# A change to a kernel

A Trainium2 kernel in Tile for eight cores. Each change is traced through the code before it is run; then its result is given, and at the end why.

## The inputs

From the reference program:

~~~python
kernel_name = 'mk_flamingo_gated_d1_seqx_r8_1472a2'
~~~

The reference program's inputs, by name, type and shape, before any split over the cores:

~~~text
x: bfloat16 [4, 256, 256]
ctx_2048: bfloat16 [4, 1601, 256]
g_xattn: bfloat16 [1]
g_ffn: bfloat16 [1]
L0_xattn_Wq: bfloat16 [256, 256]
L0_xattn_bq: bfloat16 [256]
L0_xattn_Wkv: bfloat16 [256, 512]
L0_xattn_bkv: bfloat16 [512]
L0_xattn_Wp: bfloat16 [256, 256]
L0_xattn_bp: bfloat16 [256]
L0_ffn_router_w: bfloat16 [64, 256]
L0_ffn_gate_up_proj: bfloat16 [64, 128, 256]
L0_ffn_down_proj: bfloat16 [64, 256, 64]
L0_ffn_shared_gate_w: bfloat16 [64, 256]
L0_ffn_shared_up_w: bfloat16 [64, 256]
L0_ffn_shared_down_w: bfloat16 [256, 64]
L0_ffn_shared_expert_gate_w: bfloat16 [1, 256]
~~~

## The kernel

This version passes the check below.

~~~python
import math
import concourse.bass as bass
import concourse.tile as tile
from concourse import mybir
f32 = mybir.dt.float32
bf16 = mybir.dt.bfloat16
f16 = mybir.dt.float16
ALU = mybir.AluOpType
ACT = mybir.ActivationFunctionType
AX = mybir.AxisListType
PSUM = bass.MemoryType.PSUM
RG = [list(range(8))]
NCH = 51
QB = 256
NQB = 4
MAGIC = 12582912.0
LN255 = math.log(255.0)
PAD = -30000.0
LEAD = 15
AXES = ("core_a", "core_b", "hbm")
def input_shard_spec():
    return {
        "L0_ffn_gate_up_proj": (AXES, None, None),
        "L0_ffn_down_proj": (AXES, None, None),
    }
def kernel(tc, ins, outs):
    nc = tc.nc
    ET = mybir.EngineType
    from contextlib import ExitStack
    with ExitStack() as es:
        cp = es.enter_context(tc.tile_pool(name="const", bufs=1))
        wk = es.enter_context(tc.tile_pool(name="work", bufs=2))
        pp = es.enter_context(tc.tile_pool(name="ps", bufs=1, space=PSUM))
        with tc.manual_schedule(engines={ET.PE, ET.Activation, ET.DVE, ET.Pool}):
            body(tc, nc, ins, outs, cp, wk, pp)
def body(tc, nc, ins, outs, cp, wk, pp):
    out = outs[0][:, :, :].flatten_outer_dims()
    x = ins["x"][:, :, :].flatten_outer_dims()
    ctx = ins["ctx_2048"][:, :, :].flatten_outer_dims()
    def ps2(shape=(128, 1024), dt=f32):
        return pp.tile(list(shape), dt, tag="mx", name="mx", bufs=2)
    def ps1(shape=(128, 512), dt=f32):
        return pp.tile(list(shape), dt, tag="st", name="st", bufs=3)
    def psa(shape=(128, 512), dt=f32):
        return pp.tile(list(shape), dt, tag="acc", name="acc", bufs=1)
    pid = nc.sync.partition_id()
    wqkv = cp.tile([128, 2, 768], bf16, name="wqkv")
    nc.scalar.dma_start(out=wqkv[:, :, 256:768], in_=ins["L0_xattn_Wkv"][:, :].rearrange("(k p) n -> p k n", p=128))
    bkv = cp.tile([128, 512], bf16, name="bkv")
    nc.vector.memset(bkv[:], 0.0)
    nc.scalar.dma_start(out=bkv[0:1, :], in_=ins["L0_xattn_bkv"][:].unsqueeze(0))
    nc.scalar.dma_start(out=wqkv[:, :, 0:256], in_=ins["L0_xattn_Wq"][:, :].rearrange("(k p) n -> p k n", p=128))
    bqb = cp.tile([128, 256], bf16, name="bqb")
    nc.scalar.dma_start(out=bqb[:], in_=ins["L0_xattn_bq"][:].unsqueeze(0).to_broadcast([128, 256]))
    xt = cp.tile([128, 256], bf16, name="xt")
    nc.sync.dma_start(out=xt[:], in_=x[bass.ds(pid * 128, 128), :])
    cxl = wk.tile([128, 7, 256], bf16, tag="c35", name="cxl", bufs=2)
    cmain = ctx[0:6144, :].rearrange("(i r) f -> r i f", i=6)
    nc.sync.dma_start(out=cxl[:, 6, :], in_=ctx[bass.ds(pid * 19 + 6143, 128), :])
    nc.sync.dma_start(out=cxl[:, 0:2, :], in_=cmain[bass.ds(pid * 128, 128), 0:2, :])
    nc.sync.dma_start(out=cxl[:, 2:6, :], in_=cmain[bass.ds(pid * 128, 128), 2:6, :])
    gts = cp.tile([128, 2, 1], bf16, name="gts")
    nc.sync.dma_start(out=gts[:, 0, :], in_=ins["g_xattn"][:].unsqueeze(0).to_broadcast([128, 1]))
    nc.sync.dma_start(out=gts[:, 1, :], in_=ins["g_ffn"][:].unsqueeze(0).to_broadcast([128, 1]))
    gun = cp.tile([128, 8, 256], bf16, name="gun")
    nc.sync.dma_start(out=gun[:], in_=ins["L0_ffn_gate_up_proj"][:, :, :].rearrange("e n f -> n e f"))
    dn = cp.tile([128, 2, 8, 64], bf16, name="dn")
    for k in range(2):
        nc.sync.dma_start(out=dn[:, k], in_=ins["L0_ffn_down_proj"][:, k * 128:(k + 1) * 128, :].rearrange("e p i -> p e i"))
    wp = cp.tile([32, 8, 256], bf16, name="wp")
    nc.sync.dma_start(out=wp[:], in_=ins["L0_xattn_Wp"][:, :].rearrange("(r p) f -> p r f", p=32))
    bp = cp.tile([1, 256], bf16, name="bp")
    nc.sync.dma_start(out=bp[:], in_=ins["L0_xattn_bp"][:].unsqueeze(0))
    rwn = cp.tile([65, 256], bf16, name="rwn")
    nc.sync.dma_start(out=rwn[0:64, :], in_=ins["L0_ffn_router_w"][:, :])
    nc.sync.dma_start(out=rwn[64:65, :], in_=ins["L0_ffn_shared_expert_gate_w"][:, :])
    sgun = cp.tile([128, 256], bf16, name="sgun")
    nc.sync.dma_start(out=sgun[0:64, :], in_=ins["L0_ffn_shared_gate_w"][:, :])
    nc.sync.dma_start(out=sgun[64:128, :], in_=ins["L0_ffn_shared_up_w"][:, :])
    sdn = cp.tile([128, 2, 64], bf16, name="sdn")
    nc.sync.dma_start(out=sdn[:], in_=ins["L0_ffn_shared_down_w"][:, :].rearrange("(k p) i -> p k i", p=128))
    xm = cp.tile([128, NQB, 256], bf16, name="xm")
    xmv = x.rearrange("(q s) f -> s q f", q=NQB)
    for j in range(4):
        nc.sync.dma_start(out=xm[32 * j:32 * j + 32], in_=xmv[bass.ds(pid * 32, 32), :, :])
    identf = cp.tile([128, 128], f32, name="identf")
    nc.gpsimd.memset(identf[:], 1.0)
    nc.gpsimd.affine_select(out=identf[:], in_=identf[:], compare_op=ALU.is_equal, fill=0.0, base=0, pattern=[[-1, 128]], channel_multiplier=1)
    identb = cp.tile([128, 128], bf16, name="identb")
    nc.gpsimd.tensor_copy(identb[:], identf[:])
    identh = cp.tile([128, 128], f16, name="identh")
    nc.gpsimd.tensor_copy(identh[:], identf[:])
    onesb = cp.tile([128, 128], bf16, name="onesb")
    nc.gpsimd.memset(onesb[:], 1.0)
    chalf = cp.tile([128, 1], f32, name="chalf")
    nc.gpsimd.memset(chalf[:], -0.5)
    cmagic = cp.tile([128, 1], f32, name="cmagic")
    nc.gpsimd.memset(cmagic[:], MAGIC)
    cnmagic = cp.tile([128, 1], f32, name="cnmagic")
    nc.gpsimd.memset(cnmagic[:], -MAGIC)
    onesh = cp.tile([128, 32], f16, name="onesh")
    nc.gpsimd.memset(onesh[:], 1.0)
    c1024 = cp.tile([128, 128], f16, name="c1024")
    nc.gpsimd.memset(c1024[:], 1024.0)
    qaug = cp.tile([128, 8, 2, 4, 32], f16, name="qaug")
    kaug = cp.tile([128, 2, NCH, 32], f16, name="kaug")
    padm = cp.tile([128, 2], f32, name="padm")
    def late_constants():
        nc.gpsimd.memset(qaug[:], 0.0)
        nc.gpsimd.memset(qaug[:, :, :, :, 18:19], 1.0)
        nc.gpsimd.memset(kaug[:], 0.0)
        nc.gpsimd.memset(kaug[:, :, :, 16:18], 1.0)
        nc.gpsimd.memset(padm[:], 0.0)
        nc.gpsimd.affine_select(out=padm[:, 0:1], in_=padm[:, 0:1], compare_op=ALU.is_ge, fill=PAD, base=-1, pattern=[[0, 1]], channel_multiplier=1)
        nc.gpsimd.affine_select(out=padm[:, 1:2], in_=padm[:, 1:2], compare_op=ALU.is_ge, fill=PAD, base=-14, pattern=[[0, 1]], channel_multiplier=1)
        nc.gpsimd.affine_select(out=padm[:, 1:2], in_=padm[:, 1:2], compare_op=ALU.is_ge, fill=PAD, base=18, pattern=[[0, 1]], channel_multiplier=-1)
        for h in range(2):
            nc.gpsimd.tensor_copy(kaug[:, h, 48, 18:19], padm[:, 0:1])
            nc.gpsimd.tensor_copy(kaug[:, h, 50, 18:19], padm[:, 1:2])
    sel = cp.tile([128, 2, 16], f32, name="sel")
    sel1 = cp.tile([128, 2], f32, name="sel1")
    sel4 = cp.tile([128, 32], f32, name="sel4")
    def selectors():
        for j in range(4):
            rows = slice(32 * j, 32 * j + 32)
            for h in range(2):
                nc.gpsimd.tensor_copy(sel[rows, h, :], identf[rows, 32 * j + 16 * h:32 * j + 16 * h + 16])
            nc.gpsimd.tensor_copy(sel1[rows, :], identf[rows, 32 * j:32 * j + 2])
            nc.gpsimd.tensor_copy(sel4[rows, :], identf[rows, 32 * j:32 * j + 32])
    ksend = wk.tile([128, 8, 8, 32], f16, tag="c4", name="ksend", bufs=4)
    vsend = cp.tile([128, 8, 7, 32], f32, name="vsend")
    xT = cp.tile([128, 2, 128], bf16, name="xT")
    cxT = wk.tile([128, 7, 2, 128], bf16, tag="c35", name="cxT", bufs=2)
    s6 = cp.tile([128, 6], f32, name="s6")
    mv = cp.tile([128, 2], f32, name="mv")
    ve = cp.tile([128, 1], f32, name="ve")
    rs4 = cp.tile([128, 1], f32, name="rs4")
    bq4 = cp.tile([128, 256], f32, name="bq4")
    def ctx_tr(c0, c1, eng):
        pt = ps1((128, 4, 2, 128), bf16)
        for c in range(c0, c1):
            for k in range(2):
                nc.tensor.transpose(pt[:, c - c0, k, :], cxl[:, c, k * 128:(k + 1) * 128], identb[:])
        f = nc.scalar.copy if eng == 0 else nc.vector.tensor_copy
        f(cxT[:, c0:c1], pt[:, 0:c1 - c0])
    def kv_proj(dst, c):
        nc.tensor.matmul(dst, lhsT=onesb[:], rhs=bkv[:], start=True, stop=False)
        for k in range(2):
            nc.tensor.matmul(dst, lhsT=cxT[:, c, k, :], rhs=wqkv[:, k, 256:768], start=False, stop=(k == 1))
    def quant(dst, src, g0, n):
        sh = [128, n, 16]
        sc = wk.tile(sh, f32, name=f"qs{n}")
        rc = wk.tile(sh, f32, name=f"qr{n}")
        t1 = wk.tile(sh + [16], f32, name=f"qt{n}")
        s4 = src.rearrange("p n (g d) -> p n g d", d=16)
        nc.vector.tensor_reduce(out=sc[:], in_=s4, axis=AX.X, op=ALU.max, apply_absolute_value=True)
        nc.vector.tensor_scalar(out=sc[:], in0=sc[:], scalar1=1.0 / 127.0, scalar2=1e-8, op0=ALU.mult, op1=ALU.max)
        nc.vector.reciprocal(rc[:], sc[:])
        nc.vector.tensor_tensor(out=t1[:], in0=s4, in1=rc[:].unsqueeze(3).to_broadcast(sh + [16]), op=ALU.mult)
        fl = t1[:].rearrange("p n g d -> p (n g d)")
        nc.scalar.activation(fl, fl, ACT.Identity, bias=cmagic[:])
        yield
        nc.vector.tensor_scalar(out=fl, in0=fl, scalar1=MAGIC - 127.0, scalar2=MAGIC + 127.0, op0=ALU.max, op1=ALU.min)
        for i in range(n):
            nc.vector.scalar_tensor_tensor(
                out=ksend[:, :, g0 + i, :].rearrange("p s (h d) -> p s h d", h=2),
                in0=t1[:, i].rearrange("p (s h) d -> p s h d", h=2), scalar=-MAGIC,
                in1=sc[:, i].rearrange("p (s h) -> p s h", h=2).unsqueeze(3).to_broadcast([128, 8, 2, 16]),
                op0=ALU.add, op1=ALU.mult)
        yield
    nc.vector.bn_stats(s6[:], xt[:])
    nc.vector.bn_aggr(mv[:], s6[:])
    nc.vector.tensor_scalar(out=ve[:], in0=mv[:, 1:2], scalar1=1e-5, scalar2=None, op0=ALU.add)
    nc.gpsimd.tensor_tensor(out=rs4[:], in0=ve[:], in1=chalf[:], op=ALU.pow)
    nc.gpsimd.tensor_scalar(out=rs4[:], in0=rs4[:], scalar1=-0.25, scalar2=0.0, op0=ALU.mult, op1=ALU.add)
    nc.gpsimd.tensor_scalar(out=bq4[:], in0=bqb[:], scalar1=0.25, scalar2=0.0, op0=ALU.mult, op1=ALU.add)
    late_constants()
    def kvpair(cs):
        t = ps2((128, 2, 512))
        for n, c in enumerate(cs):
            kv_proj(t[:, n, :], c)
        return t
    def vout(t, n, c):
        nc.scalar.copy(vsend[:, :, c, :], t[:, n, 256:512].rearrange("p (s m) -> p s m", s=8))
    pt = ps1((128, 4, 2, 128), bf16)
    for k in range(2):
        nc.tensor.transpose(pt[:, 1, k, :], xt[:, k * 128:(k + 1) * 128], identb[:])
    for k in range(2):
        nc.tensor.transpose(pt[:, 0, k, :], cxl[:, 6, k * 128:(k + 1) * 128], identb[:])
    nc.scalar.copy(xT[:], pt[:, 1])
    nc.scalar.copy(cxT[:, 6], pt[:, 0])
    ctx_tr(0, 2, 0)
    ctx_tr(2, 6, 1)
    pcs = psa()
    for k in range(2):
        nc.tensor.matmul(pcs[:, 0:256], lhsT=onesb[:], rhs=wqkv[:, k, 0:256], start=(k == 0), stop=(k == 1))
    csb = cp.tile([128, 256], f32, name="csb")
    nc.scalar.copy(csb[:], pcs[:, 0:256])
    tD = ps2((128, 2, 512))
    for k in range(2):
        nc.tensor.matmul(tD[:, 1, 0:256], lhsT=xT[:, k, :], rhs=wqkv[:, k, 0:256], start=(k == 0), stop=(k == 1))
    kv_proj(tD[:, 0, :], 6)
    kq = cp.tile([128, 2, 256], f32, name="kq")
    nc.vector.scalar_tensor_tensor(out=kq[:, 1, :], in0=csb[:], scalar=mv[:, 0:1], in1=tD[:, 1, 0:256], op0=ALU.mult, op1=ALU.subtract)
    nc.vector.scalar_tensor_tensor(out=kq[:, 1, :], in0=kq[:, 1, :], scalar=rs4[:], in1=bq4[:], op0=ALU.mult, op1=ALU.add)
    nc.scalar.copy(kq[:, 0, :], tD[:, 0, 0:256])
    vout(tD, 0, 6)
    qD = quant(None, kq[:], 6, 2)
    tA = kvpair((0, 1))
    next(qD)
    qA = quant(None, tA[:, :, 0:256], 0, 2)
    next(qA)
    next(qD)
    vout(tA, 0, 0)
    vout(tA, 1, 1)
    tB = kvpair((2, 3))
    qB = quant(None, tB[:, :, 0:256], 2, 2)
    next(qB)
    next(qA)
    vout(tB, 0, 2)
    vout(tB, 1, 3)
    tC = kvpair((4, 5))
    qC = quant(None, tC[:, :, 0:256], 4, 2)
    next(qC)
    next(qB)
    next(qC)
    vout(tC, 0, 4)
    vout(tC, 1, 5)
    recvk = wk.tile([128, 8, 256], f16, tag="c4", name="recvk", bufs=4)
    recvv = cp.tile([128, 8, 224], f32, name="recvv")
    with tc.collective(replica_groups=RG, shared_outs=[recvk[:]], sems=1) as cc:
        inc = cc.remote_dma_broadcast_einops(recvk[:], ksend[:].rearrange("p s c n -> p (s c n)"), remote_sem=cc.sems[0], rearrange="R p (S t) -> S p R t")
        cc.wait_inc(cc.sems[0], inc, acquire=[recvk[:]])
    with tc.collective(replica_groups=RG, shared_outs=[recvv[:]], sems=1) as cc:
        inc = cc.remote_dma_broadcast_einops(recvv[:], vsend[:].rearrange("p s c n -> p (s c n)"), remote_sem=cc.sems[0], rearrange="R p (S t) -> S p R t")
        cc.wait_inc(cc.sems[0], inc, acquire=[recvv[:]])
    selectors()
    rk = recvk[:].rearrange("p r (c h d) -> p r c h d", c=8, h=2)
    KT = [cp.tile([128, 1920], f16, name=f"KT{h}") for h in range(2)]
    QT1 = [cp.tile([128, 1024], f16, name=f"QT1_{h}") for h in range(2)]
    QT2 = [cp.tile([128, 1024], f16, name=f"QT2_{h}") for h in range(2)]
    def k_copy(h, eng, i0, i1):
        for i in range(i0, i1):
            eng(kaug[:, h, 8 * i:8 * i + 8, 0:16], rk[:, :, i, h, :])
    def k_rest(h, eng):
        for c, r in ((48, 0), (49, 7), (50, 6)):
            eng(kaug[:, h, c, 0:16], rk[:, r, 6, h, :])
    def k_tr(h, b, eng):
        pt = ps1((128, 4, 128), f16)
        for i in range(4):
            c = (b * 4 + i) * 4
            nc.tensor.transpose(pt[:, i, :], kaug[:, h, c:c + 4, :].rearrange("p c n -> p (c n)"), identh[:])
        eng(KT[h][:, b * 512:(b + 1) * 512], pt[:].rearrange("p i n -> p (i n)"))
    def k_tr_rest(h, eng):
        pt = ps1((32, 3, 128), f16)
        for i in range(3):
            nc.tensor.transpose(pt[:, i, :], kaug[:, h, 48 + i, :], identh[:])
        eng(KT[h][0:32, 1536:1920], pt[:].rearrange("p i n -> p (i n)"))
    def q_copy(h, eng):
        for rep in range(4):
            eng(qaug[:, :, h, rep, 0:16], rk[:, :, 7, h, :])
    def qtr(dst, t, h):
        nc.tensor.transpose(dst, qaug[:, t, h, :, :].rearrange("p r c -> p (r c)"), identh[:])
    def q_tr(h, t0, n, eng):
        pt = ps1((128, 512), f16)
        for t in range(n):
            qtr(pt[:, t * 128:(t + 1) * 128], t0 + t, h)
        eng(QT1[h][:, t0 * 128:(t0 + n) * 128], pt[:, 0:n * 128])
    V, S, G = nc.vector.tensor_copy, nc.scalar.copy, nc.gpsimd.tensor_copy
    q_copy(0, V)
    k_copy(0, V, 0, 6)
    k_rest(0, S)
    q_tr(0, 0, 2, S)
    k_tr(0, 0, V)
    k_tr(0, 1, S)
    k_tr(0, 2, S)
    k_tr_rest(0, S)
    q_copy(1, S)
    k_copy(1, G, 0, 6)
    k_rest(1, G)
    pmax = cp.tile([128, 2, 8, 8], f32, name="pmax")
    nm = cp.tile([128, 2, 8], f32, name="nm")
    vi = cp.tile([128, NCH, 32], f16, name="vi")
    svb = cp.tile([128, 32], f32, name="svb")
    corr = cp.tile([128, 32], f32, name="corr")
    units = [(qb, h) for qb in range(NQB) for h in range(2)]
    def p1_steps(qb, h):
        lt = lambda j, t: QT1[h][32 * j:32 * j + 32, t * 128:(t + 1) * 128]
        kt = lambda j, a, b: KT[h][32 * j:32 * j + 32, a:b]
        def full(t, g):
            def f():
                two = ps2()
                j0, blk = 2 * (g % 2), g // 2
                for q in range(2):
                    nc.tensor.matmul(two[:, q * 512:(q + 1) * 512], lhsT=lt(j0 + q, t), rhs=kt(j0 + q, blk * 512, (blk + 1) * 512), start=True, stop=True)
                nc.vector.tensor_reduce(out=pmax[:, h, t, g:g + 1], in_=two[:], axis=AX.X, op=ALU.max)
            return f
        def rest():
            two = ps2((128, 2, 512))
            ts = slice(2 * qb, 2 * qb + 2)
            for i in range(2):
                nc.tensor.matmul(two[:, i, 0:275], lhsT=lt(0, 2 * qb + i), rhs=kt(0, 1536, 1811), start=True, stop=True)
            nc.vector.tensor_reduce(out=pmax[:, h, ts, 6], in_=two[:, :, 0:275], axis=AX.X, op=ALU.max)
            nc.vector.tensor_reduce(out=nm[:, h, ts], in_=pmax[:, h, ts, 0:7], axis=AX.X, op=ALU.max, negate=True)
            nb4 = nm[:, h, ts].unsqueeze(2).to_broadcast([128, 2, 4])
            nc.vector.tensor_scalar(out=qaug[:, ts, h, :, 16], in0=nb4, scalar1=LN255, scalar2=None, op0=ALU.add)
            nc.vector.scalar_tensor_tensor(out=qaug[:, ts, h, :, 17], in0=nb4, scalar=LN255, in1=qaug[:, ts, h, :, 16], op0=ALU.add, op1=ALU.subtract)
        return [full(2 * qb + g // 6, g % 6) for g in range(12)] + [rest]
    def qt2(qb, h):
        pt = ps1((128, 256), f16)
        for t2 in range(2):
            qtr(pt[:, t2 * 128:(t2 + 1) * 128], 2 * qb + t2, h)
        nc.scalar.copy(QT2[h][:, qb * QB:(qb + 1) * QB], pt[:])
    lo = [(((0, 2 * b), (0, 2 * b + 1)), ((1, 2 * b), (1, 2 * b + 1))) for b in range(6)]
    hi = [(((2, 2 * b), (2, 2 * b + 1)), ((3, 2 * b), (3, 2 * b + 1))) for b in range(6)]
    last = (((0, 12), (0, 13)), ((0, 14),))
    cid = lambda j, i: 4 * i + j if i < 12 else 36 + i
    accS = {}
    orecvs = {}
    ust = {}
    def st_fill(u, k, prs):
        qb, h = units[u]
        d = ust[(u, k)] = {"chunks": [cid(j, i) for pr in prs for (j, i) in pr]}
        n = len(d["chunks"]) * 256
        E = d["E"] = wk.tile([128, 1024], f16, name="E", bufs=5)
        off = 0
        dsts = []
        for pr in prs:
            dst = ps1()
            for q, (j, i) in enumerate(pr):
                nc.tensor.matmul(dst[:, q * 256:(q + 1) * 256], lhsT=KT[h][32 * j:32 * j + 32, i * 128:(i + 1) * 128], rhs=QT2[h][32 * j:32 * j + 32, qb * QB:(qb + 1) * QB], start=True, stop=True)
            m = len(pr) * 256
            nc.scalar.activation(E[:, off:off + m], dst[:, 0:m], ACT.Exp)
            off += m
        R = d["R"] = wk.tile([128, 1024], f16, name="R", bufs=4)
        nc.gpsimd.tensor_scalar(out=R[:, 0:n], in0=E[:, 0:n], scalar1=1.0, scalar2=1024.0, op0=ALU.mult, op1=ALU.add)
    def accmm(u, k):
        if u not in accS:
            accS[u] = [psa(), None]
        acc = accS[u][0]
        d = ust[(u, k)]
        for which in range(2):
            src, col = (d["E"], 256) if which == 0 else (d["R"], 0)
            for q, c in enumerate(d["chunks"]):
                g = q if which == 0 else q % 2
                nc.tensor.matmul(acc[32 * g:32 * g + 32, col:col + 256], lhsT=onesh[:] if which == 0 else vi[:, c, :], rhs=src[:, q * 256:(q + 1) * 256], start=(k == 0 and which == 0), stop=True, skip_group_check=True)
    def acc_out(u):
        a = wk.tile([128, 512], f32, name=f"accS{units[u][1]}", bufs=1)
        nc.scalar.copy(a[:, 256:512], accS[u][0][:, 256:512])
        nc.scalar.copy(a[0:64, 0:256], accS[u][0][0:64, 0:256])
        accS[u][1] = a
    def finish(qb):
        po = ps1()
        for t in range(2):
            for h in range(2):
                a = accS[2 * qb + h][1]
                nc.tensor.matmul(po[:, t * 32 + h * 16:t * 32 + h * 16 + 16], lhsT=a[0:64, t * 128:(t + 1) * 128], rhs=sel[0:64, h, :], start=True, stop=True)
                nc.tensor.matmul(po[:, 64 + 4 * t + 2 * h:66 + 4 * t + 2 * h], lhsT=a[:, 256 + t * 128:256 + (t + 1) * 128], rhs=sel4[:, 0:2], start=True, stop=True)
        r4 = wk.tile([128, 4, 2], f32, name="r4")
        nc.vector.reciprocal(r4[:], po[:, 64:72].rearrange("p (g o) -> p g o", o=2))
        nc.vector.tensor_scalar(out=r4[:], in0=r4[:], scalar1=1e-8, scalar2=None, op0=ALU.max)
        pn = wk.tile([128, 2, 32], f32, name="pn")
        nc.vector.tensor_tensor(out=pn[:], in0=po[:, 0:64].rearrange("p (t n) -> p t n", t=2), in1=corr[:].unsqueeze(1).to_broadcast([128, 2, 32]), op=ALU.subtract)
        nc.vector.tensor_tensor(out=pn[:], in0=pn[:], in1=svb[:].unsqueeze(1).to_broadcast([128, 2, 32]), op=ALU.mult)
        pg = pn[:].rearrange("p t (h d) -> p (t h) d", h=2)
        nc.vector.tensor_tensor(out=pg, in0=pg, in1=r4[:, :, 0:1].to_broadcast([128, 4, 16]), op=ALU.mult)
        yield
        pt = ps1()
        for t in range(2):
            nc.tensor.transpose(pt[0:32, t * 128:(t + 1) * 128], pn[:, t, :], identf[:])
        pay = wk.tile([32, 256], bf16, name="pay", bufs=4)
        nc.scalar.copy(pay[:], pt[0:32, 0:256])
        yield
        orecv = wk.tile([32, 8, 32], bf16, name="orecv", bufs=4)
        with tc.collective(replica_groups=RG, shared_outs=[orecv[:]], sems=1) as cc:
            inc = cc.remote_dma_broadcast_einops(orecv[:], pay[:], remote_sem=cc.sems[0], rearrange="R p (S t) -> S p R t")
            cc.wait_inc(cc.sems[0], inc, acquire=[orecv[:]])
        orecvs[qb] = orecv
    tg = cp.tile([128, 2], f32, name="tg")
    hg = cp.tile([128, 1], f32, name="hg")
    wsend = cp.tile([128, 3072], bf16, name="wsend")
    wall = cp.tile([128, 8, 3072], bf16, name="wall")
    rwT = cp.tile([128, 2, 65], f32, name="rwT")
    sgT = cp.tile([128, 2, 128], bf16, name="sgT")
    sdT = cp.tile([64, 256], bf16, name="sdT")
    vfl = recvv[:].rearrange("p r n -> p (r n)")
    def v_scale():
        vm = cp.tile([128, 32], f32, name="vm")
        nc.vector.tensor_reduce(out=vm[:], in_=vfl.rearrange("p (c n) -> p n c", n=32), axis=AX.X, op=ALU.max, apply_absolute_value=True)
        yield
        yield
        pv = ps1()
        nc.tensor.transpose(pv[0:32, 0:128], vm[:], identf[:])
        vmx = cp.tile([32, 1], f32, name="vmx")
        nc.vector.tensor_reduce(out=vmx[:], in_=pv[0:32, 0:128], axis=AX.X, op=ALU.max)
        vmb = cp.tile([32, 128], f32, name="vmb")
        nc.vector.tensor_scalar(out=vmb[:], in0=identf[0:32, :], scalar1=0.0, scalar2=vmx[:], op0=ALU.mult, op1=ALU.add)
        yield
        pv2 = ps1()
        nc.tensor.matmul(pv2[:, 0:32], lhsT=vmb[:], rhs=identf[0:32, 0:32], start=True, stop=True)
        nc.vector.tensor_scalar(out=svb[:], in0=pv2[:, 0:32], scalar1=1.0 / 127.0, scalar2=1e-8, op0=ALU.mult, op1=ALU.max)
        rvb = cp.tile([128, 32], f32, name="rvb")
        nc.vector.reciprocal(rvb[:], svb[:])
        nc.gpsimd.tensor_tensor(out=vfl.rearrange("p (c n) -> p c n", n=32), in0=vfl.rearrange("p (c n) -> p c n", n=32), in1=rvb[:].unsqueeze(1).to_broadcast([128, 56, 32]), op=ALU.mult)
        yield
        yield
        yield
        yield
        nc.scalar.activation(vfl, vfl, ACT.Identity, bias=cmagic[:])
        vq = wk.tile([128, 8, 7, 32], f16, tag="c35", name="vq", bufs=2)
        vqf = vq[:].rearrange("p r c n -> p (r c n)")
        nc.scalar.activation(vqf, vfl, ACT.Identity, bias=cnmagic[:])
        yield
        yield
        yield
        for i in range(6):
            nc.vector.tensor_scalar(out=vi[:, 8 * i:8 * i + 8, :], in0=vq[:, :, i, :], scalar1=-127.0, scalar2=127.0, op0=ALU.max, op1=ALU.min)
        for c, r in ((48, 0), (49, 7), (50, 6)):
            nc.vector.tensor_scalar(out=vi[:, c, :], in0=vq[:, r, 6, :], scalar1=-127.0, scalar2=127.0, op0=ALU.max, op1=ALU.min)
        yield
        pv = ps1()
        for c in range(NCH):
            nc.tensor.matmul(pv[:, 0:32], lhsT=c1024[:], rhs=vi[:, c, :], start=(c == 0), stop=(c == NCH - 1))
        nc.scalar.copy(corr[:], pv[:, 0:32])
    def w_gu(k):
        pt = ps1((128, 8, 128), bf16)
        for e in range(8):
            nc.tensor.transpose(pt[:, e, :], gun[:, e, k * 128:(k + 1) * 128], identb[:])
        for gu in range(2):
            nc.scalar.copy(wsend[:, gu * 1024 + k * 512:gu * 1024 + (k + 1) * 512].rearrange("p (e i) -> p e i", e=8), pt[:, :, gu * 64:(gu + 1) * 64])
    def w_dn():
        pt = ps1((128, 4, 2, 128), bf16)
        for p in range(4):
            for k in range(2):
                nc.tensor.transpose(pt[:, p, k, :], dn[:, k, 2 * p:2 * p + 2, :].rearrange("p e i -> p (e i)"), identb[:])
        nc.scalar.copy(wsend[:, 2048:3072], pt[:].rearrange("p q k n -> p (q k n)"))
    def w_gather():
        with tc.collective(replica_groups=RG, shared_outs=[wall[:]], sems=1) as cc:
            inc = cc.remote_dma_broadcast_einops(wall[:], wsend[:], remote_sem=cc.sems[0], repeat="R p f -> S p R f")
            cc.wait_inc(cc.sems[0], inc, acquire=[wall[:]])
    def w_small():
        pt = ps1((128, 1024), bf16)
        for k in range(2):
            nc.tensor.transpose(pt[:, k * 66:k * 66 + 65], rwn[:, k * 128:(k + 1) * 128], identb[0:65, 0:65])
            nc.tensor.transpose(pt[:, 256 + k * 128:256 + (k + 1) * 128], sgun[:, k * 128:(k + 1) * 128], identb[:])
            nc.tensor.transpose(pt[0:64, 512 + k * 128:512 + (k + 1) * 128], sdn[:, k, :], identb[:])
        nc.scalar.copy(rwT[:], pt[:, 0:132].rearrange("p (k n) -> p k n", k=2)[:, :, 0:65])
        nc.scalar.copy(sgT[:].rearrange("p k n -> p (k n)"), pt[:, 256:512])
        nc.scalar.copy(sdT[:], pt[0:64, 512:768])
        nc.scalar.activation(tg[:].unsqueeze(2), gts[:], ACT.Tanh)
        nc.scalar.mul(hg[:], tg[:, 1:2], 0.5)
    def tail(qb):
        orecv = orecvs[qb]
        tt = lambda shape, dt, name, bufs=2: wk.tile(shape, dt, name=name, bufs=bufs)
        po = ps1()
        nc.tensor.matmul(po[:, 0:256], lhsT=onesb[0:1, :], rhs=bp[:], start=True, stop=False, skip_group_check=True)
        for r in range(8):
            for j in range(4):
                nc.tensor.matmul(po[32 * j:32 * j + 32, 0:256], lhsT=orecv[:, r, :], rhs=wp[:, r, :], start=False, stop=(r == 7), skip_group_check=True)
        x1 = tt([128, 256], f32, "x1")
        nc.vector.scalar_tensor_tensor(out=x1[:], in0=po[:, 0:256], scalar=tg[:, 0:1], in1=xm[:, qb, :], op0=ALU.mult, op1=ALU.add)
        s6 = tt([128, 6], f32, "ts6")
        nc.vector.bn_stats(s6[:], x1[:])
        m2 = tt([128, 2], f32, "tm2")
        nc.vector.bn_aggr(m2[:], s6[:])
        v2 = tt([128, 1], f32, "tv2")
        nc.vector.tensor_scalar(out=v2[:], in0=m2[:, 1:2], scalar1=1e-5, scalar2=None, op0=ALU.add)
        r2 = tt([128, 1], f32, "tr2")
        nc.gpsimd.tensor_tensor(out=r2[:], in0=v2[:], in1=chalf[:], op=ALU.pow)
        yield
        hh = tt([128, 256], f32, "hh")
        nc.vector.tensor_scalar(out=hh[:], in0=x1[:], scalar1=m2[:, 0:1], scalar2=r2[:], op0=ALU.subtract, op1=ALU.mult)
        yield
        ph = ps1()
        for k in range(2):
            nc.tensor.transpose(ph[:, k * 128:(k + 1) * 128], hh[:, k * 128:(k + 1) * 128], identf[:])
        hT = tt([128, 2, 128], f32, "hT")
        hTb = tt([128, 2, 128], bf16, "hTb")
        nc.scalar.copy(hTb[:].rearrange("p k n -> p (k n)"), ph[:, 0:256])
        nc.scalar.copy(hT[:].rearrange("p k n -> p (k n)"), ph[:, 0:256])
        yield
        th = wk.tile([128, 2, 512], f32, tag="c4", name="th", bufs=4)
        gu_ps = {}
        def gate_up(par):
            t = gu_ps[par] = ps2((128, 2, 512))
            for gu in range(2):
                for k in range(2):
                    w0 = gu * 1024 + k * 512
                    for j in range(4):
                        nc.tensor.matmul(t[32 * j:32 * j + 32, gu, :], lhsT=hTb[:, k, 0:32], rhs=wall[:, 2 * j + par, w0:w0 + 512], start=(k == 0), stop=(k == 1), skip_group_check=True)
            nc.scalar.activation(th[:, par, :], t[:, 0, :], ACT.Tanh, scale=0.5)
        def gated(par):
            t = gu_ps[par]
            nc.vector.scalar_tensor_tensor(out=th[:, par, :], in0=th[:, par, :], scalar=1.0, in1=t[:, 0, :], op0=ALU.add, op1=ALU.mult)
            nc.vector.tensor_tensor(out=th[:, par, :], in0=th[:, par, :], in1=t[:, 1, :], op=ALU.mult)
        pl = ps1()
        for k in range(2):
            nc.tensor.matmul(pl[:, 0:65], lhsT=hT[:, k, :], rhs=rwT[:, k, :], start=(k == 0), stop=(k == 1))
        for k in range(2):
            nc.tensor.matmul(pl[:, 128:256], lhsT=hTb[:, k, :], rhs=sgT[:, k, :], start=(k == 0), stop=(k == 1))
        lg = tt([128, 256], f32, "lg")
        nc.scalar.copy(lg[:, 0:65], pl[:, 0:65])
        nc.scalar.copy(lg[:, 128:256], pl[:, 128:256])
        gate_up(0)
        t8 = tt([128, 8], f32, "t8")
        nc.vector.max(t8[:], lg[:, 0:64])
        lr = tt([128, 64], f32, "lr")
        nc.vector.match_replace(lr[:], t8[:], lg[:, 0:64], -1e30)
        nmx = tt([128, 1], f32, "nmx")
        nc.vector.tensor_scalar(out=nmx[:], in0=t8[:, 0:1], scalar1=-1.0, scalar2=None, op0=ALU.mult)
        gated(0)
        yield
        gate_up(1)
        ea = tt([128, 64], f32, "ea")
        eb = tt([128, 64], f32, "eb")
        sg = tt([128, 1], f32, "sg")
        ths = tt([128, 64], f32, "ths")
        nc.scalar.activation(ea[:], lg[:, 0:64], ACT.Exp, bias=nmx[:])
        nc.scalar.activation(eb[:], lr[:], ACT.Exp, bias=nmx[:])
        nc.scalar.activation(sg[:], lg[:, 64:65], ACT.Tanh, scale=0.5)
        nc.scalar.activation(ths[:], lg[:, 128:192], ACT.Tanh, scale=0.5)
        gated(1)
        cm = tt([128, 64], f32, "cm")
        cs = tt([128, 1], f32, "cs")
        nc.vector.scalar_tensor_tensor(out=cm[:], in0=ea[:], scalar=1.0, in1=eb[:], op0=ALU.mult, op1=ALU.subtract, accum_out=cs[:])
        nc.vector.reciprocal(cs[:], cs[:])
        cw = tt([128, 16], f32, "cw")
        for j in range(4):
            rows = slice(32 * j, 32 * j + 32)
            nc.vector.tensor_scalar(out=cw[rows, :], in0=cm[rows, 16 * j:16 * j + 16], scalar1=cs[rows, :], scalar2=hg[rows, :], op0=ALU.mult, op1=ALU.mult)
        act = tt([128, 1024], bf16, "act")
        def weigh(hf, eng):
            eng.tensor_tensor(out=act[:, hf * 512:(hf + 1) * 512].rearrange("p (e i) -> p e i", e=8), in0=th[:, hf, :].rearrange("p (e i) -> p e i", e=8), in1=cw[:, hf * 8:hf * 8 + 8].unsqueeze(2).to_broadcast([128, 8, 64]), op=ALU.mult)
        weigh(0, nc.vector)
        weigh(1, nc.vector)
        nc.gpsimd.tensor_scalar(out=sg[:], in0=sg[:], scalar1=0.5, scalar2=0.5, op0=ALU.mult, op1=ALU.add)
        nc.vector.tensor_tensor(out=sg[:], in0=sg[:], in1=hg[:], op=ALU.mult)
        nc.vector.scalar_tensor_tensor(out=ths[:], in0=ths[:], scalar=1.0, in1=lg[:, 128:192], op0=ALU.add, op1=ALU.mult)
        acts = tt([128, 64], bf16, "acts")
        nc.vector.scalar_tensor_tensor(out=acts[:], in0=ths[:], scalar=sg[:], in1=lg[:, 192:256], op0=ALU.mult, op1=ALU.mult)
        yield
        aT = tt([128, 8, 128], bf16, "aT")
        asT = tt([64, 128], bf16, "asT")
        aTf = aT[:].rearrange("p b n -> p (b n)")
        def act_tr(hf, eng):
            pa = ps1((128, 512), bf16)
            for b in range(4):
                nc.tensor.transpose(pa[:, b * 128:(b + 1) * 128], act[:, (hf * 4 + b) * 128:(hf * 4 + b + 1) * 128], identb[:])
            eng(aTf[:, hf * 512:(hf + 1) * 512], pa[:])
        act_tr(0, nc.scalar.copy)
        yield
        act_tr(1, nc.vector.tensor_copy)
        pas = ps1((128, 128), bf16)
        nc.tensor.transpose(pas[0:64, :], acts[:], identb[:])
        nc.scalar.copy(asT[:], pas[0:64, :])
        yield
        y = ps1()
        for b in range(8):
            for j in range(4):
                w0 = 2048 + (b % 4) * 256
                nc.tensor.matmul(y[32 * j:32 * j + 32, 0:256], lhsT=aT[:, b, 32 * j:32 * j + 32], rhs=wall[:, 2 * j + b // 4, w0:w0 + 256], start=(b == 0), stop=(b == 7), skip_group_check=True)
        nc.tensor.matmul(y[0:32, 0:256], lhsT=asT[:, 0:32], rhs=sdT[:], start=False, stop=True, skip_group_check=True)
        ysb = tt([128, 256], f32, "ysb")
        nc.scalar.copy(ysb[:], y[:, 0:256])
        yield
        pf = ps1()
        nc.tensor.matmul(pf[0:32, 0:256], lhsT=sel4[:], rhs=ysb[:], start=True, stop=True)
        yo = tt([32, 256], bf16, "yo", 2)
        nc.vector.tensor_tensor(out=yo[:], in0=pf[0:32, 0:256], in1=x1[0:32, :], op=ALU.add)
        every = wk.tile([32, 8, 256], bf16, tag="c4", name="every", bufs=4)
        with tc.collective(replica_groups=RG, shared_outs=[every[:]], sems=1) as cc:
            inc = cc.remote_dma_broadcast_einops(every[:], yo[:], remote_sem=cc.sems[0], repeat="R p f -> S p R f")
            cc.wait_inc(cc.sems[0], inc, acquire=[every[:]])
        nc.sync.dma_start(out=out[qb * QB:(qb + 1) * QB, :].rearrange("(r p) f -> p r f", p=32), in_=every[:])
    p1 = []
    for u, (qb, h) in enumerate(units):
        sts = p1_steps(qb, h)
        p1 += [(f, u if k == 12 else None) for k, f in enumerate(sts)]
    ready = {}
    def run_p1(i):
        if i < len(p1):
            p1[i][0]()
            if p1[i][1] is not None:
                ready[p1[i][1]] = i
    jobs = []
    def run_jobs():
        for g in list(jobs):
            if next(g, 1) == 1:
                jobs.remove(g)
    def block(qb):
        yield from finish(qb)
        for _ in range(3):
            yield
        if qb < 3:
            while tails_open[0] <= qb:
                yield
        yield from tail(qb)
    def seq(*fs):
        for f in fs:
            f()
            yield
    tails_open = [0]
    jobs.append(v_scale())
    jobs.append(seq(
        lambda: q_tr(1, 0, 2, S), lambda: k_tr(1, 0, S), lambda: k_tr(1, 1, S), lambda: (k_tr(1, 2, S), k_tr_rest(1, S)),
        lambda: q_tr(0, 2, 3, S), lambda: q_tr(1, 2, 3, S), lambda: q_tr(0, 5, 3, S), lambda: q_tr(1, 5, 3, S),
        lambda: w_gu(0), lambda: w_gu(1), w_dn, w_gather, w_small))
    for i in range(LEAD):
        run_p1(i)
        run_jobs()
        if 0 in ready and ready[0] == i - 1:
            qt2(*units[0])
    NS = 13 * 8
    for s in range(NS + 3):
        i = s + LEAD
        u, k = divmod(s, 13)
        for w in ready:
            if w > 0 and ready[w] == i - 2:
                qt2(*units[w])
        if s < NS:
            if k == 0:
                los, his = list(lo), list(hi)
            if k == 12:
                prs = last
            else:
                want = his if (i % 13) % 2 == 0 else los
                prs = (want or his or los).pop(0)
            st_fill(u, k, prs)
        run_p1(i)
        if s >= 3:
            u3, k3 = divmod(s - 3, 13)
            accmm(u3, k3)
            if k3 == 12:
                acc_out(u3)
                if u3 % 2 == 1:
                    jobs.append(block(u3 // 2))
        if i >= len(p1) and (i - len(p1)) % 4 == 0:
            tails_open[0] += 1
        run_jobs()
    tails_open[0] = 4
    while jobs:
        run_jobs()
~~~

## The check

Each version is built for the chip and then run in the instruction-level simulator with its race detector on. The run must end, and the outputs must be finite and agree with the reference within bounds. A version can fail by a data race, a semaphore race, a deadlock, NaN or inf, wrong values, a read of memory that it has not written, or a refusal by the build. The simulator fills memory that was never written with NaN and refuses most reads of bytes that still belong to an earlier tile. Tile gives a tile its slot at its first write; tiles of one tag take their slots in the order in which the code first writes them, while other ready work may be reordered; a deadlock over slots is found when the kernel is built. The race detector takes semaphore waits and drains, with what follows from them, as order. Queue order serves between TensorE's matmuls and transposes, except in the row-tile case below; on another engine it does not order a compute instruction's write after an earlier compute instruction's read, whatever the distance. It also counts as data races, when nothing orders them, two engines on one PSUM bank and 32-partition quadrant, reads included; two matmuls from different row tiles of one tiling mode into one bank and quadrant; and two Pool instructions in which different Q7 cores both read or both write the same 16 partitions, the cores being counted from each operand's start partition. A wait on an engine's compute instruction covers its earlier compute instructions. Most reads of SBUF or PSUM bytes last written under another tensor's name are refused, padding included.

## Change 1, to the kernel above

~~~diff
--- before.py
+++ after.py
@@ -117,15 +117,17 @@
         for h in range(2):
             nc.gpsimd.tensor_copy(kaug[:, h, 48, 18:19], padm[:, 0:1])
             nc.gpsimd.tensor_copy(kaug[:, h, 50, 18:19], padm[:, 1:2])
-    sel = cp.tile([128, 2, 16], f32, name="sel")
-    sel1 = cp.tile([128, 2], f32, name="sel1")
-    sel4 = cp.tile([128, 32], f32, name="sel4")
+    sel = cp.tile([128, 2, 18], f32, name="sel")
+    sel4 = cp.tile([128, 32], bf16, name="sel4")
     def selectors():
+        nc.gpsimd.memset(sel[:], 0.0)
         for j in range(4):
             rows = slice(32 * j, 32 * j + 32)
             for h in range(2):
-                nc.gpsimd.tensor_copy(sel[rows, h, :], identf[rows, 32 * j + 16 * h:32 * j + 16 * h + 16])
-            nc.gpsimd.tensor_copy(sel1[rows, :], identf[rows, 32 * j:32 * j + 2])
+                if j < 2:
+                    nc.gpsimd.tensor_copy(sel[rows, h, 0:16], identf[rows, 32 * j + 16 * h:32 * j + 16 * h + 16])
+                else:
+                    nc.gpsimd.tensor_copy(sel[rows, h, 14 + j:15 + j], identf[rows, 32 * j:32 * j + 1])
             nc.gpsimd.tensor_copy(sel4[rows, :], identf[rows, 32 * j:32 * j + 32])
     ksend = wk.tile([128, 8, 8, 32], f16, tag="c4", name="ksend", bufs=4)
     vsend = cp.tile([128, 8, 7, 32], f32, name="vsend")
@@ -339,37 +341,41 @@
             accS[u] = [psa(), None]
         acc = accS[u][0]
         d = ust[(u, k)]
-        for which in range(2):
-            src, col = (d["E"], 256) if which == 0 else (d["R"], 0)
-            for q, c in enumerate(d["chunks"]):
-                g = q if which == 0 else q % 2
-                nc.tensor.matmul(acc[32 * g:32 * g + 32, col:col + 256], lhsT=onesh[:] if which == 0 else vi[:, c, :], rhs=src[:, q * 256:(q + 1) * 256], start=(k == 0 and which == 0), stop=True, skip_group_check=True)
+        n = len(d["chunks"])
+        def av(q):
+            g = q % 2
+            nc.tensor.matmul(acc[32 * g:32 * g + 32, 0:256], lhsT=vi[:, d["chunks"][q], :], rhs=d["R"][:, q * 256:(q + 1) * 256], start=(k == 0 and q < 2), stop=True, skip_group_check=True)
+        def sm(q):
+            g = 3 if q == 3 else 2
+            nc.tensor.matmul(acc[32 * g:32 * g + 32, 0:256], lhsT=onesh[:], rhs=d["E"][:, q * 256:(q + 1) * 256], start=(k == 0 and q in (0, 3)), stop=True, skip_group_check=True)
+        for f, q in ((sm, 0), (av, 0), (av, 1), (sm, 1), (av, 2), (av, 3), (sm, 2), (sm, 3)):
+            if q < n:
+                f(q)
     def acc_out(u):
-        a = wk.tile([128, 512], f32, name=f"accS{units[u][1]}", bufs=1)
-        nc.scalar.copy(a[:, 256:512], accS[u][0][:, 256:512])
-        nc.scalar.copy(a[0:64, 0:256], accS[u][0][0:64, 0:256])
+        a = wk.tile([128, 256], f32, name=f"accS{units[u][1]}", bufs=2)
+        nc.scalar.copy(a[:], accS[u][0][:, 0:256])
         accS[u][1] = a
     def finish(qb):
-        po = ps1()
+        po = ps1((128, 4, 18))
         for t in range(2):
             for h in range(2):
-                a = accS[2 * qb + h][1]
-                nc.tensor.matmul(po[:, t * 32 + h * 16:t * 32 + h * 16 + 16], lhsT=a[0:64, t * 128:(t + 1) * 128], rhs=sel[0:64, h, :], start=True, stop=True)
-                nc.tensor.matmul(po[:, 64 + 4 * t + 2 * h:66 + 4 * t + 2 * h], lhsT=a[:, 256 + t * 128:256 + (t + 1) * 128], rhs=sel4[:, 0:2], start=True, stop=True)
-        r4 = wk.tile([128, 4, 2], f32, name="r4")
-        nc.vector.reciprocal(r4[:], po[:, 64:72].rearrange("p (g o) -> p g o", o=2))
+                nc.tensor.matmul(po[:, 2 * t + h, :], lhsT=accS[2 * qb + h][1][:, t * 128:(t + 1) * 128], rhs=sel[:, h, :], start=True, stop=True)
+        r4 = wk.tile([128, 4, 1], f32, name="r4")
+        nc.vector.tensor_reduce(out=r4[:, :, 0], in_=po[:, :, 16:18], axis=AX.X, op=ALU.add)
+        nc.vector.reciprocal(r4[:], r4[:])
         nc.vector.tensor_scalar(out=r4[:], in0=r4[:], scalar1=1e-8, scalar2=None, op0=ALU.max)
         pn = wk.tile([128, 2, 32], f32, name="pn")
-        nc.vector.tensor_tensor(out=pn[:], in0=po[:, 0:64].rearrange("p (t n) -> p t n", t=2), in1=corr[:].unsqueeze(1).to_broadcast([128, 2, 32]), op=ALU.subtract)
-        nc.vector.tensor_tensor(out=pn[:], in0=pn[:], in1=svb[:].unsqueeze(1).to_broadcast([128, 2, 32]), op=ALU.mult)
         pg = pn[:].rearrange("p t (h d) -> p (t h) d", h=2)
-        nc.vector.tensor_tensor(out=pg, in0=pg, in1=r4[:, :, 0:1].to_broadcast([128, 4, 16]), op=ALU.mult)
+        nc.vector.tensor_tensor(out=pg.rearrange("p (t h) d -> p t h d", h=2), in0=po[:, :, 0:16].rearrange("p (t h) d -> p t h d", h=2), in1=corr[:].rearrange("p (h d) -> p h d", h=2).unsqueeze(1).to_broadcast([128, 2, 2, 16]), op=ALU.subtract)
+        nc.vector.tensor_tensor(out=pg, in0=pg, in1=r4[:].to_broadcast([128, 4, 16]), op=ALU.mult)
         yield
         pt = ps1()
         for t in range(2):
             nc.tensor.transpose(pt[0:32, t * 128:(t + 1) * 128], pn[:, t, :], identf[:])
         pay = wk.tile([32, 256], bf16, name="pay", bufs=4)
         nc.scalar.copy(pay[:], pt[0:32, 0:256])
+        yield
+        yield
         yield
         orecv = wk.tile([32, 8, 32], bf16, name="orecv", bufs=4)
         with tc.collective(replica_groups=RG, shared_outs=[orecv[:]], sems=1) as cc:
@@ -421,7 +427,8 @@
         pv = ps1()
         for c in range(NCH):
             nc.tensor.matmul(pv[:, 0:32], lhsT=c1024[:], rhs=vi[:, c, :], start=(c == 0), stop=(c == NCH - 1))
-        nc.scalar.copy(corr[:], pv[:, 0:32])
+        nc.vector.tensor_tensor(out=corr[:], in0=pv[:, 0:32], in1=svb[:], op=ALU.mult)
+        nc.vector.tensor_tensor(out=sel[:, :, 0:16], in0=sel[:, :, 0:16], in1=svb[:].rearrange("p (h d) -> p h d", h=2), op=ALU.mult)
     def w_gu(k):
         pt = ps1((128, 8, 128), bf16)
         for e in range(8):
@@ -457,16 +464,15 @@
         for r in range(8):
             for j in range(4):
                 nc.tensor.matmul(po[32 * j:32 * j + 32, 0:256], lhsT=orecv[:, r, :], rhs=wp[:, r, :], start=False, stop=(r == 7), skip_group_check=True)
-        x1 = tt([128, 256], f32, "x1")
+        x1 = tt([128, 256], f32, "x1", 4)
         nc.vector.scalar_tensor_tensor(out=x1[:], in0=po[:, 0:256], scalar=tg[:, 0:1], in1=xm[:, qb, :], op0=ALU.mult, op1=ALU.add)
         s6 = tt([128, 6], f32, "ts6")
         nc.vector.bn_stats(s6[:], x1[:])
         m2 = tt([128, 2], f32, "tm2")
         nc.vector.bn_aggr(m2[:], s6[:])
-        v2 = tt([128, 1], f32, "tv2")
-        nc.vector.tensor_scalar(out=v2[:], in0=m2[:, 1:2], scalar1=1e-5, scalar2=None, op0=ALU.add)
         r2 = tt([128, 1], f32, "tr2")
-        nc.gpsimd.tensor_tensor(out=r2[:], in0=v2[:], in1=chalf[:], op=ALU.pow)
+        nc.vector.tensor_scalar(out=r2[:], in0=m2[:, 1:2], scalar1=1e-5, scalar2=None, op0=ALU.add)
+        nc.gpsimd.tensor_tensor(out=r2[:], in0=r2[:], in1=chalf[:], op=ALU.pow)
         yield
         hh = tt([128, 256], f32, "hh")
         nc.vector.tensor_scalar(out=hh[:], in0=x1[:], scalar1=m2[:, 0:1], scalar2=r2[:], op0=ALU.subtract, op1=ALU.mult)
@@ -477,18 +483,21 @@
         hT = tt([128, 2, 128], f32, "hT")
         hTb = tt([128, 2, 128], bf16, "hTb")
         nc.scalar.copy(hTb[:].rearrange("p k n -> p (k n)"), ph[:, 0:256])
-        nc.scalar.copy(hT[:].rearrange("p k n -> p (k n)"), ph[:, 0:256])
+        nc.vector.tensor_copy(hT[:].rearrange("p k n -> p (k n)"), ph[:, 0:256])
         yield
         th = wk.tile([128, 2, 512], f32, tag="c4", name="th", bufs=4)
         gu_ps = {}
-        def gate_up(par):
+        def tanh(par):
+            nc.scalar.activation(th[:, par, :], gu_ps[par][:, 0, :], ACT.Tanh, scale=0.5)
+        def gate_up(par, act=True):
             t = gu_ps[par] = ps2((128, 2, 512))
             for gu in range(2):
                 for k in range(2):
                     w0 = gu * 1024 + k * 512
                     for j in range(4):
                         nc.tensor.matmul(t[32 * j:32 * j + 32, gu, :], lhsT=hTb[:, k, 0:32], rhs=wall[:, 2 * j + par, w0:w0 + 512], start=(k == 0), stop=(k == 1), skip_group_check=True)
-            nc.scalar.activation(th[:, par, :], t[:, 0, :], ACT.Tanh, scale=0.5)
+            if act:
+                tanh(par)
         def gated(par):
             t = gu_ps[par]
             nc.vector.scalar_tensor_tensor(out=th[:, par, :], in0=th[:, par, :], scalar=1.0, in1=t[:, 0, :], op0=ALU.add, op1=ALU.mult)
@@ -508,9 +517,8 @@
         nc.vector.match_replace(lr[:], t8[:], lg[:, 0:64], -1e30)
         nmx = tt([128, 1], f32, "nmx")
         nc.vector.tensor_scalar(out=nmx[:], in0=t8[:, 0:1], scalar1=-1.0, scalar2=None, op0=ALU.mult)
-        gated(0)
-        yield
-        gate_up(1)
+        yield
+        gate_up(1, False)
         ea = tt([128, 64], f32, "ea")
         eb = tt([128, 64], f32, "eb")
         sg = tt([128, 1], f32, "sg")
@@ -519,7 +527,8 @@
         nc.scalar.activation(eb[:], lr[:], ACT.Exp, bias=nmx[:])
         nc.scalar.activation(sg[:], lg[:, 64:65], ACT.Tanh, scale=0.5)
         nc.scalar.activation(ths[:], lg[:, 128:192], ACT.Tanh, scale=0.5)
-        gated(1)
+        tanh(1)
+        gated(0)
         cm = tt([128, 64], f32, "cm")
         cs = tt([128, 1], f32, "cs")
         nc.vector.scalar_tensor_tensor(out=cm[:], in0=ea[:], scalar=1.0, in1=eb[:], op0=ALU.mult, op1=ALU.subtract, accum_out=cs[:])
@@ -531,14 +540,17 @@
         act = tt([128, 1024], bf16, "act")
         def weigh(hf, eng):
             eng.tensor_tensor(out=act[:, hf * 512:(hf + 1) * 512].rearrange("p (e i) -> p e i", e=8), in0=th[:, hf, :].rearrange("p (e i) -> p e i", e=8), in1=cw[:, hf * 8:hf * 8 + 8].unsqueeze(2).to_broadcast([128, 8, 64]), op=ALU.mult)
-        weigh(0, nc.vector)
+        weigh(0, nc.gpsimd)
+        nc.gpsimd.tensor_scalar(out=sg[:], in0=sg[:], scalar1=0.5, scalar2=0.5, op0=ALU.mult, op1=ALU.add)
+        gated(1)
         weigh(1, nc.vector)
-        nc.gpsimd.tensor_scalar(out=sg[:], in0=sg[:], scalar1=0.5, scalar2=0.5, op0=ALU.mult, op1=ALU.add)
         nc.vector.tensor_tensor(out=sg[:], in0=sg[:], in1=hg[:], op=ALU.mult)
         nc.vector.scalar_tensor_tensor(out=ths[:], in0=ths[:], scalar=1.0, in1=lg[:, 128:192], op0=ALU.add, op1=ALU.mult)
         acts = tt([128, 64], bf16, "acts")
         nc.vector.scalar_tensor_tensor(out=acts[:], in0=ths[:], scalar=sg[:], in1=lg[:, 192:256], op0=ALU.mult, op1=ALU.mult)
         yield
+        if qb < 3:
+            yield
         aT = tt([128, 8, 128], bf16, "aT")
         asT = tt([64, 128], bf16, "asT")
         aTf = aT[:].rearrange("p b n -> p (b n)")
@@ -560,13 +572,16 @@
                 w0 = 2048 + (b % 4) * 256
                 nc.tensor.matmul(y[32 * j:32 * j + 32, 0:256], lhsT=aT[:, b, 32 * j:32 * j + 32], rhs=wall[:, 2 * j + b // 4, w0:w0 + 256], start=(b == 0), stop=(b == 7), skip_group_check=True)
         nc.tensor.matmul(y[0:32, 0:256], lhsT=asT[:, 0:32], rhs=sdT[:], start=False, stop=True, skip_group_check=True)
-        ysb = tt([128, 256], f32, "ysb")
+        ysb = tt([128, 256], bf16, "ysb")
         nc.scalar.copy(ysb[:], y[:, 0:256])
         yield
         pf = ps1()
         nc.tensor.matmul(pf[0:32, 0:256], lhsT=sel4[:], rhs=ysb[:], start=True, stop=True)
-        yo = tt([32, 256], bf16, "yo", 2)
+        yo = tt([32, 256], bf16, "yo", 4)
         nc.vector.tensor_tensor(out=yo[:], in0=pf[0:32, 0:256], in1=x1[0:32, :], op=ALU.add)
+        yield
+        yield
+        yield
         every = wk.tile([32, 8, 256], bf16, tag="c4", name="every", bufs=4)
         with tc.collective(replica_groups=RG, shared_outs=[every[:]], sems=1) as cc:
             inc = cc.remote_dma_broadcast_einops(every[:], yo[:], remote_sem=cc.sems[0], repeat="R p f -> S p R f")
~~~

### Trace

1. Hunks in order.
   - `sel` becomes [128,2,18] and is cleared by Pool. Its rows 64 and 96 feed columns 16 and 17. `sel1` goes, and `sel4` becomes bf16.
   - `accmm` puts the E sums in columns 0:256 of quadrants 2 and 3 of the `acc` bank. `acc_out` becomes one 256-column copy with two slots.
   - `finish` uses one matmul per (t,h) into `po` [128,4,18], then a reduce of columns 16:18. Two yields are added.
   - `v_scale` multiplies `corr` and `sel` by `svb` on DVE.
   - The tail gives `x1` four slots, computes `r2` in place, moves the `hT` copy to DVE, delays `gated(0)` and `tanh(1)`, puts `weigh(0)` on Pool, makes `ysb` bf16, gives `yo` four slots and adds yields.

2. Selector contents. For j=0,1, `sel[rows, h, 0:16]` takes identity columns 32j+16h onward, so rows 16h+d and 32+16h+d select d. For j=2, `14 + j` is column 16 and `identf[rows, 64:65]` is one at row 64. For j=3 it is column 17 with a one at row 96. Every other byte is zero from the memset, so no read meets unwritten bytes.

3. Do the memset and the row copies race on Pool? The memset writes partitions 32-47 with core 2, while the copy starting at partition 32 writes them with core 0. The Trainium skill's GPSIMD page says consecutive Pool instructions are no barrier between cores and that a semaphore wait is needed. The two writes overlap in one tile, which is a tracked write-after-write dependency, and Tile generates the semaphores for those. A wait on the memset also covers earlier Pool work, including the full-width reads of `identf`. This closes on the dependency tracking, but it is the newest kind of Pool pair here.

4. Accumulation flags in `accmm`. At k=0 there are four chunks.
   - Quadrant 2: `sm(0)` starts; `sm(1)` and `sm(2)` add.
   - Quadrant 0: `av(0)` starts; `av(2)` adds.
   - Quadrant 1: `av(1)` starts; `av(3)` adds.
   - Quadrant 3: `sm(3)` starts.

   A middle k starts nothing. At k=12, n is 3, so quadrant 3 is simply not touched. Does one start wipe another group? The Trainium skill's PSUM page gives the zero region as bank × written quadrants, and each group has its own quadrant. All these matmuls use 128 rows, so no different row tiles meet. The flags hold.

5. Slots around `accmm`. When `st_fill` runs at step s, the live E and R tiles are those of s-3 to s. That is four against five E slots and four R slots. `acc` is one slot: `acc_out(u)` is emitted before the next unit's k=0. The copy `a[:]` reads 128 rows, all four quadrants written.

6. `finish` arithmetic. `po[:, 2t+h, 0:16]` is svb times the sum of rows from quadrants 0 and 1. Columns 16 and 17 are the two E sums, which together cover every chunk once. `corr` now holds svb·1024·Σvi, so the subtraction leaves svb·ΣviE, and `r4` divides it. The dropped `svb` multiply is therefore paid for. Each `start=True` matmul writes its own 18 columns and accumulates nothing, so shared bank bits do not matter.
   Precision: the rounding of about 2^-24 on sums of a few million is near one unit, against numerators scaled by at least 255. That is small beside the int8 quantisation.

7. Operand shapes. The subtract has three free dims, (36,2),(18,2),(1,16), for `po`, and a zero step on t for `corr`. The passing `quant` already uses three free dims on the same instruction. Only `po` is in PSUM, as the one-PSUM-input limit asks. The reduce writes `r4[:, :, 0]`, [128,4] in fp32. `r4[:].to_broadcast([128, 4, 16])` starts from [128,4,1].

8. Is `sel` scaled before use, and once? `v_scale` runs once per `run_jobs` and has eleven yields, so its last part runs at i=11. The first `finish` is appended when s-3 = 25, at i=43. The DVE multiply reads Pool's bytes and PE reads DVE's, all tracked.

9. Two readers of `ph`: `nc.scalar.copy(hTb...` and now `nc.vector.tensor_copy(hT...`. Neither depends on the other's data, and both read one bank and four quadrants. The skill's PSUM page counts read with read as a collision. Is anything ordering them? `ph` is one tile, and Tile's bank tracker serializes any same-bank pair of two engines within a tensor. The DVE copy therefore waits for the ACT copy.

10. `mx` slots with `gated(0)` delayed. Tails open at i=104, 108 and 112. The gate steps are therefore 107/108, 111/112 and 115/116, and for qb=3, whose block is appended at i=121, 131/132. The last `p1` item is i=103. Between a tail's two gate steps no other `ps2` is written, so the two slots hold gu 0 and gu 1. Both are read before the next tail's first. `tanh(1)` precedes `gated(1)`, and `gated(0)` precedes the Pool `weigh(0)`. `tanh` and `gated` on one bank are ordered through `th`.

11. Tag `c4`, four slots, in first-write order: ksend, recvk, th0 (107), th1 (111), th2 (115), every0 (116), every1 (120), every2 (124), th3 (131), every3 (139). The fifth to tenth writes need ksend, recvk, th0, th1, th2 and every0 respectively. All of those have their last accessors emitted earlier: th0 ends at 108, th1 at 112, th2 at 116. No slot wait points forward. Collectives keep the same order on every core (every2 at 124 before orecv3 at 125), so no cross-core cycle appears.

12. Other tail tiles. `act` is live from 108 to 111 for qb 0, and the next is first written at 112, within two slots. `x1` lives from 104 to 113 while tails 1 and 2 open at 108 and 112, so four slots suffice. `r2` is written by DVE, raised by Pool in place, then read by DVE. `weigh(0, nc.gpsimd)` reads only SBUF at partition 0, and DVE fills the other half of `act`. The later sg multiply on DVE waits for Pool.

13. `pf`: `sel4` and `ysb` are both bf16, a legal pair, and no other reader of `sel4` remains. Rounding four partial sums to bf16 before a bf16 output stays at that output's own scale.

14. Space. The growth is +2048 for `x1`, +1024 for `yo`, -1024 for `ysb`, -64 for `v2` and -64 for the selectors, or 1920 bytes. The const pool sums to 128,576 bytes with 32-byte padding. In the work pool: c35 7168, c4 16384, quant 4608, E 10240, R 8192, accS 4096, r4 and pn 576, pay and orecv 4096, x1 4096, tail statistics 192, hh 2048, hT 2048, hTb 1024, lg 2048, the small tiles from t8 to cw 2944, act 4096, acts 256, aT 4096, asT 512, ysb 1024, yo 2048. That is 81,792. The total is 210,368 against about 208 KiB (224 KiB less 16 KiB, the Trainium skill's SBUF page), leaving about 2,400 bytes. PSUM keeps 4+3+1 banks.

15. Weighing. No certain fault appears. The riskiest new access is the two-engine read of `ph`, closed by the bank tracker. Next is the Pool memset against the row copies of `sel`, closed by Tile's write-after-write dependency. The space margin is thin but positive. The forecast is a pass.

Verdict before the run: it passes the check (chance of passing: 82 in 100).

### Result

The version passed the check.

## Why change 1 passed

A near version deadlocked:

~~~text
concourse.bass_interp.DeadlockException: Deadlock detected!
Tile x1_3311 (needed by I-3312, InstTensorScalarPtr from kernel.py::468) is waiting for a slot of tag 'x1' (without tag= or offset=, a tile's tag is its name) of pool 'work' (bufs=2); all of that tag's slots are held by x1_2838, x1_3049.
If the tiles on a line above must be live at the same time, raise bufs= for their tag or give some of them another tag.
Core 0, ins I-3314, InstBNStats from kernel.py::470 deadlocked waiting for instruction I-3312, InstTensorScalarPtr from kernel.py::468 to complete in instruction I-3314
[cut]
~~~

From that version to this one:

~~~diff
--- before.py
+++ after.py
@@ -465,5 +465,5 @@
             for j in range(4):
                 nc.tensor.matmul(po[32 * j:32 * j + 32, 0:256], lhsT=orecv[:, r, :], rhs=wp[:, r, :], start=False, stop=(r == 7), skip_group_check=True)
-        x1 = tt([128, 256], f32, "x1")
+        x1 = tt([128, 256], f32, "x1", 4)
         nc.vector.scalar_tensor_tensor(out=x1[:], in0=po[:, 0:256], scalar=tg[:, 0:1], in1=xm[:, qb, :], op0=ALU.mult, op1=ALU.add)
         s6 = tt([128, 6], f32, "ts6")
@@ -578,5 +578,5 @@
         pf = ps1()
         nc.tensor.matmul(pf[0:32, 0:256], lhsT=sel4[:], rhs=ysb[:], start=True, stop=True)
-        yo = tt([32, 256], bf16, "yo", 2)
+        yo = tt([32, 256], bf16, "yo", 4)
         nc.vector.tensor_tensor(out=yo[:], in0=pf[0:32, 0:256], in1=x1[0:32, :], op=ALU.add)
         yield
~~~

The schedule could most easily have broken at the `x1` slots. The rule comes from the message: a tile waits until one of its tag's slots is free. `x1` is first written when a tail opens and last read by `nc.vector.tensor_tensor(out=yo[:], in0=pf[0:32, 0:256], in1=x1[0:32, :], op=ALU.add)`.

Tails 0, 1 and 2 open at i = 104, 108 and 112. The kernel before the change reached that read eight steps after opening. For tail 0 that is 112, and `run_jobs` runs `block(0)` before `block(2)`, so two slots were enough. The added `if qb < 3:` yield moves the read to 113. At 112 three `x1` tiles are therefore live.

With two slots, the third write on DVE waits for a release that depends on a read emitted later on the same manually ordered engine. The message shows this: `x1_3311` waits while `x1_2838` and `x1_3049` hold both slots, and `InstBNStats` I-3314 waits for I-3312. By the count above these three are tails 0, 1 and 2: the write of the third blocks DVE, so the fourth is never reached. `x1 = tt([128, 256], f32, "x1", 4)` removes the wait. The other changed line, `yo`, is not named by the message, and by count each `yo` tile is sent (116, 120) before the next is written (117, 121). By count three `x1` slots would do (not run). Tail 3 opens at 128, after the reads at 113, 117 and 121.

The trace in hindsight. The forecast was right. Step 12 decided it: `x1` lives from 104 to 113 while tails open at 108 and 112, which needs three slots of the four. The near version's message confirms that two are too few. Step 15 does not rank this risk, although step 12 closed it.

Recounted: 128,576 + 81,792 = 210,368 bytes, leaving about 2,400; eleven yields in `v_scale`; `c4` first writes of `th` and `every` from 107 to 139.

Step 6's "sums of a few million" rests on a guess about the data; its 255 comes from the code, which adds `LN255` to the negated row maximum, so that each row's largest E is about 255. The pass settles for these inputs the doubts about values, the `sel` memset order under the checker, and the `ph` reads. It settles nothing about the chip.

To carry over. When added yields lengthen a tile's life across staggered tails on a manually ordered engine, count the tiles of its tag live at each first write, including the order of jobs within one step, and compare with `bufs`.
